# Thinning of the semaphore waits in the layer-2 (six-head attention) pipeline across the Vector, Scalar, Tensor and GpSimd engines

A Trainium2 kernel in raw Bass, reviewed for correctness before it was run.

## The reference

~~~python
import numpy as np
import jax
import jax.numpy as jnp
def _softmax(x, axis=-1):
    return jax.nn.softmax(x, axis=axis)
def _gelu(x):
    return jax.nn.gelu(x, approximate=True)
def _silu(x):
    return jax.nn.silu(x)
def _sigmoid(x):
    return jax.nn.sigmoid(x)
def _layernorm(x, axis=-1, eps=1e-05):
    m = jnp.mean(x, axis=axis, keepdims=True)
    v = jnp.var(x, axis=axis, keepdims=True)
    return (x - m) / jnp.sqrt(v + eps)
def _scatter_add(tgt, idx, src, axis=0):
    return tgt.at[idx].add(src)
def _segment_sum(src, seg, n):
    return jax.ops.segment_sum(src, seg, n)
kernel_name = 'mk_gnn_resnorm_d4_gnn_r16_d47cf1'
def setup_inputs(seed: int=0):
    np.random.seed(seed)
    _w = jnp.asarray
    def _rec_inputs():
        import jax
        import jax.numpy as jnp
        _gk = jax.random.key(seed)
        x = -0.000202 + 1 * jax.random.normal(jax.random.fold_in(_gk, 1), (6250, 64), jnp.float32)
        _s = jax.random.randint(jax.random.fold_in(_gk, 2), (50000,), 0, 6250, jnp.int32)
        _d = jax.random.randint(jax.random.fold_in(_gk, 3), (50000,), 0, 6250, jnp.int32)
        _loop = jnp.arange(6250, dtype=jnp.int32)
        src = jnp.concatenate([_s, _d, _loop])
        dst = jnp.concatenate([_d, _s, _loop])
        _o = jnp.argsort(dst, stable=True)
        src = src[_o]
        dst = dst[_o]
        edge_type_16 = jax.random.randint(jax.random.fold_in(_gk, 13), (106250,), 0, 16, jnp.int32)
        edge_type_8 = jax.random.randint(jax.random.fold_in(_gk, 14), (106250,), 0, 8, jnp.int32)
        return (x, src, dst, edge_type_16, edge_type_8)
    x, src, dst, edge_type_16, edge_type_8 = _rec_inputs()
    def _L0_gnn_setup():
        import jax, jax.numpy as jnp
        import numpy as np
        N_NODES = 6250
        N_EDGES = 62500
        D_IN = 64
        D_OUT = 64
        N_RELS = 16
        key = jax.random.key(seed)
        k1, k2, k3, k4, k5 = jax.random.split(key, 5)
        feat = jax.random.normal(k1, (N_NODES, D_IN), dtype=jnp.float32)
        weight = jax.random.normal(k2, (N_RELS, D_IN, D_OUT), dtype=jnp.float32) * 0.05
        src = jax.random.randint(k3, (N_EDGES,), 0, N_NODES)
        dst = jax.random.randint(k4, (N_EDGES,), 0, N_NODES)
        etypes = jax.random.randint(k5, (N_EDGES,), 0, N_RELS)
        return {'feat': feat, 'weight': weight, 'src': src, 'dst': dst, 'etypes': etypes}
    _L0_gnn_all = _L0_gnn_setup()
    _L0_gnn_in = {k: v for k, v in _L0_gnn_all.items() if k in ('weight',)}
    del _L0_gnn_all
    def _L1_gnn_setup():
        import jax, jax.numpy as jnp
        import numpy as np
        N_NODES = 3125
        N_EDGES = 50000
        FEAT_DIM = 64
        key = jax.random.key(seed)
        k1, k2, k3 = jax.random.split(key, 3)
        x = jax.random.normal(k1, (N_NODES, FEAT_DIM), dtype=jnp.float32)
        beta = jnp.ones((1,), dtype=jnp.float32)
        row_index = jnp.sort(jax.random.randint(k2, (N_EDGES,), 0, N_NODES, dtype=jnp.int32))
        col_index = jax.random.randint(k3, (N_EDGES,), 0, N_NODES, dtype=jnp.int32)
        return {'x': x, 'beta': beta, 'row_index': row_index, 'col_index': col_index}
    _L1_gnn_all = _L1_gnn_setup()
    _L1_gnn_in = {k: v for k, v in _L1_gnn_all.items() if k in ('beta',)}
    del _L1_gnn_all
    def _L2_gnn_setup():
        import jax, jax.numpy as jnp
        import numpy as np
        N = 3125
        E = 50000
        H = 6
        F_IN = 64
        F_OUT = 64
        NEG_SLOPE = 0.2
        key = jax.random.key(seed)
        k1, k2, k3, k4, k5 = jax.random.split(key, 5)
        x = jax.random.normal(k1, (N, F_IN), jnp.float32)
        edge_idx = jax.random.randint(k2, (2, E), 0, N, dtype=jnp.int64)
        scale = 1.0 / np.sqrt(F_IN)
        W_l = jax.random.normal(k3, (F_IN, H * F_OUT), jnp.float32) * scale
        W_r = jax.random.normal(k4, (F_IN, H * F_OUT), jnp.float32) * scale
        att = jax.random.normal(k5, (H, F_OUT), jnp.float32) * scale
        bias = jnp.zeros((F_OUT,), jnp.float32)
        return {'x': x, 'edge_idx': edge_idx, 'W_l': W_l, 'W_r': W_r, 'att': att, 'bias': bias}
    _L2_gnn_all = _L2_gnn_setup()
    _L2_gnn_in = {k: v for k, v in _L2_gnn_all.items() if k in ('W_l', 'W_r', 'att', 'bias')}
    del _L2_gnn_all
    def _L3_gnn_setup():
        import jax, jax.numpy as jnp
        import numpy as np
        N_NODES = 6250
        N_EDGES = 100000
        IN_FEAT = 64
        OUT_FEAT = 64
        NUM_RELS = 8
        NUM_BASES = 2
        key = jax.random.key(seed)
        k_feat, k_w, k_c, k_lw, k_src, k_dst, k_et = jax.random.split(key, 7)
        feat = jax.random.normal(k_feat, (N_NODES, IN_FEAT), dtype=jnp.float32)
        bound = 1.0 / np.sqrt(IN_FEAT)
        W = jax.random.uniform(k_w, (NUM_BASES, IN_FEAT, OUT_FEAT), dtype=jnp.float32, minval=-bound, maxval=bound)
        coeff = jax.random.normal(k_c, (NUM_RELS, NUM_BASES), dtype=jnp.float32)
        h_bias = jnp.zeros((OUT_FEAT,), dtype=jnp.float32)
        loop_weight = jax.random.normal(k_lw, (IN_FEAT, OUT_FEAT), dtype=jnp.float32) * (1.0 / np.sqrt(IN_FEAT))
        src = jax.random.randint(k_src, (N_EDGES,), 0, N_NODES, dtype=jnp.int32)
        dst = jax.random.randint(k_dst, (N_EDGES,), 0, N_NODES, dtype=jnp.int32)
        etypes = jax.random.randint(k_et, (N_EDGES,), 0, NUM_RELS, dtype=jnp.int32)
        return {'feat': feat, 'W': W, 'coeff': coeff, 'h_bias': h_bias, 'loop_weight': loop_weight, 'src': src, 'dst': dst, 'etypes': etypes}
    _L3_gnn_all = _L3_gnn_setup()
    _L3_gnn_in = {k: v for k, v in _L3_gnn_all.items() if k in ('W', 'coeff', 'h_bias', 'loop_weight')}
    del _L3_gnn_all
    return {'x': x, 'src': src, 'dst': dst, 'edge_type_16': edge_type_16, 'edge_type_8': edge_type_8, 'L0_gnn_weight': _L0_gnn_in['weight'], 'L1_gnn_beta': _L1_gnn_in['beta'], 'L2_gnn_W_l': _L2_gnn_in['W_l'], 'L2_gnn_W_r': _L2_gnn_in['W_r'], 'L2_gnn_att': _L2_gnn_in['att'], 'L2_gnn_bias': _L2_gnn_in['bias'], 'L3_gnn_W': _L3_gnn_in['W'], 'L3_gnn_coeff': _L3_gnn_in['coeff'], 'L3_gnn_h_bias': _L3_gnn_in['h_bias'], 'L3_gnn_loop_weight': _L3_gnn_in['loop_weight']}
def reference(x, src, dst, edge_type_16, edge_type_8, L0_gnn_weight, L1_gnn_beta, L2_gnn_W_l, L2_gnn_W_r, L2_gnn_att, L2_gnn_bias, L3_gnn_W, L3_gnn_coeff, L3_gnn_h_bias, L3_gnn_loop_weight):
    import jax
    import jax.numpy as jnp
    def _L0_gnn_ref(feat, weight, src, dst, etypes):
        import jax, jax.numpy as jnp
        import numpy as np
        N_NODES = 6250
        N_EDGES = 62500
        D_IN = 64
        D_OUT = 64
        N_RELS = 16
        h = feat[src]
        n_rels = weight.shape[0]
        e, d_out = (h.shape[0], weight.shape[2])
        def step(m, rw):
            r, w_r = rw
            mask = jnp.where(etypes == r, 1.0, 0.0).astype(h.dtype)
            m = m + mask[:, None] * (h @ w_r)
            return (m, None)
        m0 = jnp.zeros((e, d_out), dtype=h.dtype)
        m, _ = jax.lax.scan(step, m0, (jnp.arange(n_rels), weight))
        out = jax.ops.segment_sum(m, dst, num_segments=feat.shape[0])
        return out
    def _L1_gnn_ref(x, beta, row_index, col_index):
        import jax, jax.numpy as jnp
        import numpy as np
        N_NODES = 3125
        N_EDGES = 50000
        FEAT_DIM = 64
        N = x.shape[0]
        eps = 1e-08
        xn = x * jax.lax.rsqrt(jnp.sum(x * x, axis=-1, keepdims=True) + eps)
        att = beta[0] * jnp.sum(xn[row_index] * xn[col_index], axis=-1)
        m = jax.ops.segment_max(att, row_index, num_segments=N)
        m = jnp.where(jnp.isfinite(m), m, 0.0)
        e = jnp.exp(att - m[row_index])
        denom = jax.ops.segment_sum(e, row_index, num_segments=N)
        alpha = e / jnp.maximum(denom[row_index], 1e-16)
        out = jax.ops.segment_sum(alpha[:, None] * x[col_index], row_index, num_segments=N)
        return out
    def _L2_gnn_ref(x, edge_idx, W_l, W_r, att, bias):
        import jax, jax.numpy as jnp
        import numpy as np
        N = 3125
        E = 50000
        H = 6
        F_IN = 64
        F_OUT = 64
        NEG_SLOPE = 0.2
        n = x.shape[0]
        loops = jnp.arange(n, dtype=edge_idx.dtype)
        src = jnp.concatenate([edge_idx[0], loops])
        dst = jnp.concatenate([edge_idx[1], loops])
        gl = (x @ W_l).reshape(n, H, F_OUT)
        gr = (x @ W_r).reshape(n, H, F_OUT)
        s = jax.nn.leaky_relu(gl[src] + gr[dst], NEG_SLOPE)
        e = jnp.einsum('ehf,hf->eh', s, att)
        m = jax.ops.segment_max(e, dst, num_segments=n)
        p = jnp.exp(e - m[dst])
        denom = jax.ops.segment_sum(p, dst, num_segments=n)
        alpha = p / (denom[dst] + 1e-16)
        msg = alpha[:, :, None] * gl[src]
        out = jax.ops.segment_sum(msg, dst, num_segments=n)
        out = out.mean(axis=1) + bias
        return jax.nn.selu(out)
    def _L3_gnn_ref(feat, W, coeff, h_bias, loop_weight, src, dst, etypes):
        import jax, jax.numpy as jnp
        import numpy as np
        N_NODES = 6250
        N_EDGES = 100000
        IN_FEAT = 64
        OUT_FEAT = 64
        NUM_RELS = 8
        NUM_BASES = 2
        n_nodes, in_feat = feat.shape
        num_bases = coeff.shape[1]
        out_feat = W.shape[-1]
        msg = coeff[etypes][:, :, None] * feat[src][:, None, :]
        agg = jax.ops.segment_sum(msg, dst, num_segments=n_nodes)
        h = agg.reshape(n_nodes, num_bases * in_feat) @ W.reshape(num_bases * in_feat, out_feat)
        h = h + h_bias
        h = h + feat @ loop_weight
        return h
    edge_index = jnp.stack([src, dst])
    x = _layernorm(x + _L0_gnn_ref(x, L0_gnn_weight, src, dst, edge_type_16), axis=-1)
    x = _layernorm(x + _L1_gnn_ref(x, L1_gnn_beta, src, dst), axis=-1)
    x = _layernorm(x + _L2_gnn_ref(x, edge_index, L2_gnn_W_l, L2_gnn_W_r, L2_gnn_att, L2_gnn_bias), axis=-1)
    x = _layernorm(x + _L3_gnn_ref(x, L3_gnn_W, L3_gnn_coeff, L3_gnn_h_bias, L3_gnn_loop_weight, src, dst, edge_type_8), axis=-1)
    return x
_drawn_inputs = setup_inputs
def setup_inputs(seed=0):
    import zlib
    import numpy as np
    out = dict(_drawn_inputs(seed))
    spreads = {'L2_gnn_bias': (0.0, 0.1), 'L3_gnn_h_bias': (0.0, 0.295)}
    factors = {}
    for name, (base, spread) in spreads.items():
        noise = np.random.default_rng([zlib.crc32(name.encode()), seed]).standard_normal(out[name].shape)
        drawn = base * np.exp(spread * noise) if base else spread * noise
        out[name] = jnp.asarray(drawn.astype(out[name].dtype))
    for name, factor in factors.items():
        out[name] = (out[name] * factor).astype(out[name].dtype)
    return out
~~~

## The kernel before

This version passed the check below.

Parts that the change does not touch are left out, as marked.

~~~python
import math
from contextlib import ExitStack
import concourse.bass as bass
from concourse import mybir
P = 128
D = 64
N = 6250
NL = 49
NN = P * NL
E = 106250
NC = 832
EP = P * NC
CH = 16
NCH = NC // CH
R0 = 16
R3 = 8
NBS = 2
H = 6
HW = H * 65
RW = HW + H
R1 = 65 + D
BIG = 1e30
SKIP = 200000.0
GN = 7
NG = NL // GN
NB = (NN + 511) // 512
HV = 4
NX = 6
N1 = 5
NGR = CH // 4
FR = 5
N0 = 8
RA = 4
LAM, ALP = 1.0507009873554805, 1.6732632423543772
HF = ((1999, 8), (1361, 9), (1733, 7), (1117, 10), (1871, 6), (1553, 9))
TWINS = [(a_, b_) for a_ in range(len(HF)) for b_ in range(a_)]
NPR = len(TWINS)
# ... lines 38 to 49 left out
def gathered_before(L, b):
    late = sum(16 * CH // 2 for n in (N0, N1)[0:L] if b == (NCH - 1) % n)
    return sum(16 * CH // h * len(range(b // h, NCH, n)) for n, h in ((N0, 1), (N1, 1), (NX, 2), (4, 1))[0:L] if b // h < n) - late
def stored_before(L, b):
    late = sum(m for l, (m, n) in enumerate(((16, N0), (16, 3), (48, 2))[0:L]) if b == (NCH - 1) % n)
    return sum(16 * len(range(b, NCH, n)) for n in (N0, 3, 2, 3)[0:L] if b < n) + late
# ... lines 56 to 59 left out
def build(nc, x, src, dst, et16, et8, w0, beta, wl, wr, att, bias2, w3, coeff, hbias, loopw, out):
# ... lines 61 to 63 left out
    ALU = mybir.AluOpType
    ACT = mybir.ActivationFunctionType
    AX = mybir.AxisListType.X
    def dram(name, shape, dt=F32):
        return nc.dram_tensor(name, shape, dt).ap()
# ... lines 69 to 79 left out
    with ExitStack() as ctx:
# ... lines 81 to 89 left out
        names += ["gx", "cx", "st", "sc", "co", "cf"]
        names += [f"g_{i}" for i in range(2 * NX)] + [f"s_{i}" for i in range(N0)]
        names += [f"ys{i}" for i in range(4)] + [f"nod_{i}" for i in range(2)]
        S = {n: ctx.enter_context(nc.semaphore("k_" + n)) for n in names}
        def sb(name, shape, dt=F32):
            return ctx.enter_context(nc.sbuf_tensor(name, shape, dt))
# ... lines 96 to 101 left out
        X = sb("X", [P, NL, D])
        R = sb("R", [P, NL, D])
# ... lines 104 to 108 left out
        KH = sb("KH", [P, P])
        LOH = sb("LOH", [P, NL])
# ... lines 111 to 123 left out
        WB = sb("WB", [P, D])
        LW = sb("LW", [P, 2, D])
        WLR = sb("WLR", [P, H * D])
        WS = sb("WS", [D, H * D])
# ... lines 128 to 141 left out
        ARENA = 38400
        AR = sb("AR", [P, ARENA])
# ... lines 144 to 154 left out
        PS = [ctx.enter_context(nc.psum_tensor(f"ps{i}", [P, 512], F32)) for i in range(8)]
        def load(e, o, i, sem):
            e.dma_start(o, i, allow_slow_non_contiguous=True).then_inc(S[sem], 16)
        def gather(o, table, idx, sem):
            g.indirect_dma_start(out=o, out_offset=None, in_=table,
                                 in_offset=bass.IndirectOffsetOnAxis(ap=idx, axis=0)).then_inc(S[sem], 16)
        def scatter(table, i, idx, sem):
            g.indirect_dma_start(out=table, out_offset=bass.IndirectOffsetOnAxis(ap=idx, axis=0), in_=i, in_offset=None,
                                 bounds_check=EP - 1, oob_is_err=False).then_inc(S[sem], 16)
        def chunk_view(st, c):
# ... lines 165 to 171 left out
        AF = AR[:, 0:NC * 2].bitcast(I32)
# ... lines 173 to 182 left out
        dlo = arena(4000, NC).bitcast(I32)
        pf, cont, key, df_, eqn, inv, pos, eqc = (sm[:, k:k + 1] for k in range(3, 11))
        dg = arena(6000, 2, P)
        ohh = arena(17400, CH * 98 // 2).bitcast(BF16).rearrange("p (j a) -> p j a", j=CH)
# ... lines 187 to 193 left out
        HS = arena(20000, len(HF), NC).bitcast(I32)
        HD = arena(20000 + len(HF) * NC, len(HF), NC).bitcast(I32)
# ... lines 196 to 199 left out
        IO = arena(5000, NN).bitcast(I32)
        CN = arena(5000 + NN, NN)
        JJ = arena(5000 + 2 * NN, NN)
        RR = arena(5000 + 3 * NN, NC, 4).bitcast(I32)
# ... lines 204 to 271 left out
        def masks_v(e, c, k):
            e.wait_ge(S["pl"], 5)
            c.then(lambda: v.tensor_copy(pf, pidx))
            c.up(v.tensor_copy(df_, Df[:, 0:1]))
            c.up(v.tensor_tensor(eqn, Df[:, NC - 1:NC], dnf, ALU.is_equal))
            c.then(lambda: v.tensor_scalar(inv, pf, 126.5, None, op0=ALU.is_lt))
            c.then(lambda: v.tensor_tensor(cont, eqn, inv, ALU.mult))
            c.then(lambda: v.tensor_scalar(key, Df[:, NC - 1:NC], 1.0, None, op0=ALU.add))
# ... lines 280 to 291 left out
            c.then(lambda: v.reduce_sum(eqc, scr, AX))
            c.then(lambda: v.tensor_scalar(pos, pf, float(NC), -1.0, op0=ALU.mult, op1=ALU.add))
            c.then(lambda: v.tensor_tensor(pos, pos, eqc, ALU.add))
            c.then(lambda: v.tensor_copy(fixg[:], pos))
# ... lines 296 to 329 left out
        def carries_v(e, c):
            c.hold()
            v.tensor_scalar(ramps, ident[:], pf, None, op0=ALU.mult).then_inc(S["tl"], 1)
            e.wait_ge(S["pmd"], 1)
            c.then(lambda: v.tensor_scalar(upto, PS[1][:, 2 * P:3 * P], float(NL), key, op0=ALU.mult, op1=ALU.is_le))
# ... lines 335 to 400 left out
        NBUF = 4
        GB = arena(13200, NBUF, CH * D)
# ... lines 403 to 422 left out
        def gates0_a(e, i):
            c, j0, n = UN0[i]
            e.wait_ge(S["init"], 13)
            if n == CH and i >= 2:
                e.wait_ge(S["sc"], scans_upto(UN0, D, i - 1))
# ... lines 428 to 456 left out
        def linear_chunk_g(e, tab, idx, c):
            b = c % N0
            buf = ring0(c)
            if c >= N0:
                e.wait_ge(S[f"s_{b}"], 16 * (c // N0))
                if c - N0 + 1 < FR:
                    e.wait_ge(S["lin0"], lin_at(c - N0 + 1, 0))
                elif c - N0 + 1 == FR:
                    e.wait_ge(S["st"], 1)
            for j in range(CH):
# ... lines 467 to 474 left out
        def linear_chunk_v(e, c):
            buf, prev = ring0(c), ring0(c - 1)
            e.wait_ge(S["rc"], 24 * (c + 1))
            for j in range(CH):
                if c == 0 and j == 0:
                    continue
                if c or j > 1:
                    e.wait_ge(S["lin0"], lin_at(c, j) - 1)
                v.scalar_tensor_tensor(out=buf[:, j, :], in0=buf[:, j - 1, :] if j else prev[:, CH - 1, :],
                                       scalar=gf[:, c * CH + j:c * CH + j + 1], in1=buf[:, j, :],
                                       op0=ALU.mult, op1=ALU.add).then_inc(S["lin0"], 1)
        def linear_chunk_y(e, st, c):
            if c < FR:
                e.wait_ge(S["lin0"], lin_at(c, CH - 1))
                load(e, columns_view(st, c * CH, CH), ring0(c).rearrange("p j d -> p (j d)"), f"s_{c % N0}")
            for i, (cu, j0, n) in enumerate(UN0):
                if cu == c:
                    e.wait_ge(S["co"], i + 1)
                    load(e, columns_view(st, c * CH + j0, n), ring0(c)[:, j0:j0 + n, :].rearrange("p j d -> p (j d)"),
                         f"s_{c % N0}")
        Tl0 = t0v(len(UN0) - 1)[:, :, CH // 2 - 1]
        Z0 = arena(20000, 2, CH * RA * D)
        zT0 = arena(28192, 2, 1024)
        WAB = arena(30300, 2, RA * D)
# ... lines 499 to 502 left out
        YB = ((4, 5), (6, 1))
# ... lines 504 to 571 left out
        def stored_all(e, L, n):
            more = (16, 16, 48, 16)[L]
            for b in range(n):
                e.wait_ge(S[f"s_{b}"], stored_before(L, b) + 16 * len(range(b, NCH, n)) + (more if b == (NCH - 1) % n else 0))
        def node_gathers(L, q, NBt, st):
            nb = NBt[:, q % 2, :].rearrange("p (l d) -> p l d", l=GN)
# ... lines 578 to 690 left out
        def gates1_a(e, c):
            if c >= 3:
                e.wait_ge(S["sc"], raised("sc", 1) + 3 * (c - 2))
            else:
                e.wait_ge(S["init"], 16)
            gates_a(gx1(c), c * CH, CH).then_inc(S["gx"], 1)
        def summed1_a(e, c):
            e.wait_ge(S["sc"], raised("sc", 1) + 3 * (c + 1))
            if c >= 3:
                e.wait_ge(S[f"s_{c % 3}"], stored_before(1, c % 3) + 16 * (c // 3))
            n = CH // 2 if c == NCH - 1 else CH
            Sv = S1[:, c % 3, :].rearrange("p (j d) -> p j d", j=CH)
# ... lines 703 to 746 left out
        def soft1(e, c, i):
# ... lines 748 to 758 left out
            if i <= 1:
                m = v.tensor_tensor(TM1[:, :, 32 * i:32 * i + 32], Gv[:, :, 32 * i:32 * i + 32],
                                    xf1(c, i).rearrange("p d j -> p j d"), ALU.mult)
            elif i == 2:
                m = v.reduce_sum(e1, TM1, AX)
            elif i == 3:
                m = v.tensor_tensor(e1, e1, Gv[:, :, D], ALU.mult)
            elif i == 4:
                m = v.tensor_tensor_scan(mf1, Bn[:, c * CH:(c + 1) * CH], e1, Sp[:, CH - 1, 65:66] if c else -BIG,
                                         ALU.add, ALU.max)
            elif i == 5:
                m = v.tensor_tensor_scan(m1[:, ::-1], Bn[:, c * CH + 1:(c + 1) * CH + 1][:, ::-1], mf1[:, ::-1],
                                         -BIG, ALU.add, ALU.max)
            elif i == 6:
                m = v.tensor_tensor(pe_[:, 0:CH], e1, m1, ALU.subtract)
            elif i == 7:
                m = v.scalar_tensor_tensor(out=pe_[:, CH:CH + 1], in0=Sp[:, CH - 1, 65:66], scalar=Bn[:, c * CH:c * CH + 1],
                                           in1=m1[:, 0:1], op0=ALU.add, op1=ALU.subtract)
            else:
                if c >= 3:
                    e.wait_ge(S[f"s_{c % 3}"], stored_before(1, c % 3) + 16 * (c // 3))
                m = v.tensor_copy(Sv[:, :, 65], m1)
            m.then_inc(S["q1"], 1)
# ... lines 782 to 815 left out
        KE = arena(15400, P)
        LOE = arena(15600, NL)
# ... lines 818 to 823 left out
        def ends_v(e, c):
            c.hold()
            v.tensor_scalar(ramp1, ident[:], pf, None, op0=ALU.mult).then_inc(S["el"], 1)
            c.then(lambda: v.tensor_tensor(ke, df_, inv, ALU.subtract))
            e.wait_ge(S["ep"], 1)
# ... lines 829 to 853 left out
        def layer1_v(e):
            for bank in (5, 6, 7):
                v.memset(PS[bank][:], 0.0).then_inc(S["init"], 1)
            ends_v(e, vc)
            for i in range(4):
# ... lines 859 to 902 left out
        def layer1_y(e):
            for c in range(NCH):
                e.wait_ge(S["q1"], q1_at(c + 1))
                n = CH // 2 if c == NCH - 1 else CH
                for j in range(0, CH, n):
                    e.wait_ge(S["co"], raised("co", 1) + c + 1 + j // n)
                    load(e, columns_view(s1, c * CH + j, n), S1[:, c % 3, j * 66:(j + n) * 66], f"s_{c % 3}")
        def mend_tiles(heads, base):
            aw = heads * 65
# ... lines 912 to 919 left out
        def mend_max_v(e, c, L, Tl, heads, base, i):
# ... lines 921 to 931 left out
            if i < nb:
                k_ = min(3, heads - 3 * i)
                c.then(lambda: v.tensor_tensor(mk[:, 3 * i:3 * i + k_, :], PS[i][:, 0:k_ * P].rearrange("p (a b) -> p a b", b=P),
                                               bc(msk[:].unsqueeze(1), [P, k_, P]), ALU.add))
            elif i == nb:
                c.then(lambda: v.tensor_reduce(res, mk, AX, ALU.max))
            else:
                c.hold()
                v.tensor_tensor(mseg, ml, mseg, ALU.subtract).then_inc(S["mv"], 1)
        def mend_soft_v(e, c, L, Tl, heads, base):
            aw = heads * 65
            fr, dgm, mk, Ts, mseg, mc, Mx, w1, w2 = mend_tiles(heads, base)
            e.wait_ge(*((S["co"], raised("co", 2)) if L == 1 else (S["t2"], NC - 1)))
            e.wait_ge(S["ma"], 3 * L - 2)
            Tv = Tl[:, 0:aw].rearrange("p (h d) -> p h d", h=heads)
# ... lines 947 to 992 left out
        WP = arena(30000, 2, 3 * P)
        VP = arena(30800, 2, 32)
# ... lines 995 to 1041 left out
        def own_e_t(e, u):
# ... lines 1043 to 1053 left out
            if u:
                e.wait_ge(S["or"], u)
            for i in range(n):
                m = t.transpose(PS[7][:, i * P:(i + 1) * P], eto[:, u % 2, i * P:(i + 1) * P], ident[:])
            m.then_inc(S["of"], 1)
        def own_e_a(e, u):
            w_ = (4 - u % 2) * P
            e.wait_ge(S["oe"], u + 1)
            if u >= 2:
                e.wait_ge(S["of"], u - 1)
            s.copy(eto[:, u % 2, 0:w_], PS[6][:, 0:w_]).then_inc(S["ofo"], 1)
        def own_r_v(e, u):
            q, hf = divmod(u, 2)
            n = 4 - hf
            view = PS[7][:, 0:n * P].rearrange("p (i t x) -> p i x t", i=n, t=4)[:, :, 0:H, :]
            cols = slice(q * GN + hf, q * GN + hf + 2 * n - 1, 2)
            e.wait_ge(S["of"], u + 1)
            v.reduce_sum(es[:, cols, :], view, AX).then_inc(S["or"], 1)
        XS = arena(0, NX, CH * P)
        xi2 = arena(12300, P)
        S2 = arena(13312, 2, CH * RW)
        XT2 = arena(25984, 6, 512)
        RL2 = arena(29056, 5, 3 * 512)
        eb = arena(36736, H, CH)
        mf2 = arena(36832, H, CH)
        mb2 = arena(36928, H, CH)
        Bb = arena(37024, H * CH + 1)
        Bf = Bb[:, 0:H * CH].rearrange("p (h j) -> p h j", h=H)
        pf2 = arena(37216, 2, H * (CH + 1))
        pw2 = PS[5][:, 0:H * (CH + 1)]
        tmp2 = PS[5][:, 112:112 + HW].rearrange("p (h d) -> p h d", h=H)
        ETs = arena(37810, 512)
        logits = PS[7][:].rearrange("p (i q x) -> p x q i", i=4, q=4)[:, 0:H]
        B2 = 4 * CH * P
        T2 = S2[:, (NCH - 1) % 2, :].rearrange("p (j d) -> p j d", j=CH)[:, CH - 1, :]
        def xsv(c):
            return XS[:, c % NX, :].rearrange("p (j d) -> p j d", j=CH)
        def s2v(c):
            return S2[:, c % 2, :].rearrange("p (j d) -> p j d", j=CH)
        def p2v(c):
            return pf2[:, c % 2, 0:H * CH].rearrange("p (h j) -> p h j", h=H)
        def q2_at(c):
            return 6 * c - 2 if c else 0
        def p2_end(c):
            return 9 * c + 8
        def g2_chunk(e, c, general):
            for j in range(CH):
                if c >= NX and j % 2 == 0:
                    e.wait_ge(S["p2"], p2_end(c - NX) - 7 + j // 2)
                    e.wait_ge(S["ap"], 33 * (c - NX) + 1 + 2 * (j + 2))
                sem = f"g_{2 * (c % NX) + j // 8}"
                gather(xsv(c)[:, j, :], xt2, Si[:, c * CH + j:c * CH + j + 1], "to" if general else sem)
            if general:
                e.wait_ge(S["to"], 16 * CH * (NCH + c + 1))
                for j in range(CH):
                    gather(xsv(c)[:, j, D:P], xd, Dd[:, c * CH + j:c * CH + j + 1], f"g_{2 * (c % NX) + j // 8}")
        def fill2(e, c, j):
            cur, prv = xsv(c), xsv(c - 1)
            if j % 8 == 0:
                k = 2 * (c % NX) + j // 8
                e.wait_ge(S[f"g_{k}"], gathered_before(2, k) + 8 * CH * (c // NX + 1))
            if c == 0 and j == 0:
                e.wait_ge(S["xdi"], 32)
                v.tensor_copy(cur[:, 0, D:P], xi2[:, 0:D]).then_inc(S["f2"], 1)
                return
            e.wait_ge(S["f2"], 16 * c + j)
            v.copy_predicated(cur[:, j, D:P], bc(gi[:, c * CH + j:c * CH + j + 1], [P, D]),
                              cur[:, j - 1, D:P] if j else prv[:, CH - 1, D:P]).then_inc(S["f2"], 1)
        def pt_t(e, u):
            c, q = divmod(u, NGR)
            if q % 2 == 0:
                e.wait_ge(S["f2"], 16 * c + 4 * q + 8)
            if u >= 2:
                e.wait_ge(S["at"], u - 1)
            for i in range(4):
                m = t.transpose(PS[u % 2][:, i * P:(i + 1) * P], xsv(c)[:, 4 * q + i, :], ident[:])
            m.then_inc(S["pt"], 1)
        def pt_a(e, u):
            e.wait_ge(S["pt"], u + 1)
            if u >= 6:
                e.wait_ge(S["pe"], (u - 6) // NGR + 1)
            s.copy(XT2[:, u % 6, :], PS[u % 2][:]).then_inc(S["at"], 1)
        def pm_t(e, u, ch):
            k = 3 * u + ch
            if ch == 0:
                e.wait_ge(S["at"], u + 1)
            if k >= 3:
                e.wait_ge(S["ar"], k - 2)
            t.matmul(PS[2 + k % 3][:], WLR[:, ch * P:(ch + 1) * P], XT2[:, u % 6, :], start=True, stop=True).then_inc(S["pm"], 1)
        def pm_a(e, u, ch):
            k = 3 * u + ch
            e.wait_ge(S["pm"], k + 1)
            if ch == 0 and u >= 5:
                e.wait_ge(S["pe"], (u - 5) // NGR + 1)
            s.activation(RL2[:, u % 5, ch * 512:(ch + 1) * 512], PS[2 + k % 3][:], ACT.Relu).then_inc(S["ar"], 1)
        def pe_t(e, c, ch):
            if ch == 0 and c:
                e.wait_ge(S["ae"], c)
            for q in range(NGR):
                u = c * NGR + q
                e.wait_ge(S["ar"], 3 * u + 3)
                w_, m_ = (A8[:, ch, :], RL2[:, u % 5, ch * 512:(ch + 1) * 512]) if ch < 3 else (Vm[:], XT2[:, u % 6, :])
                m = t.matmul(PS[6][32 * q:32 * q + 32, :], w_, m_, start=(ch == 0), stop=(ch == 3))
            if ch == 3:
                m.then_inc(S["pe"], 1)
        def pe_a(e, c):
            e.wait_ge(S["pe"], c + 1)
            if c:
                e.wait_ge(S["pf"], c)
            s.copy(ETs, PS[6][:]).then_inc(S["ae"], 1)
        def pf_t(e, c):
            e.wait_ge(S["ae"], c + 1)
            if c:
                e.wait_ge(S["q2"], q2_at(c - 1) + (5 if c > 1 else 4))
            for i in range(4):
                m = t.transpose(PS[7][:, i * P:(i + 1) * P], ETs[:, i * P:(i + 1) * P], ident[:])
            m.then_inc(S["pf"], 1)
        def pf_a(e, c):
            e.wait_ge(S["pf"], c + 1)
            s.copy(eb.rearrange("p h (q i) -> p h q i", q=4), logits).then_inc(S["ab"], 1)
        def chunk2_t(e, c):
            for q in range(NGR):
                u = c * NGR + q
                pt_t(e, u)
                if u == 0:
                    continue
                for ch in range(3):
                    pm_t(e, u - 1, ch)
                    if c and q == 1:
                        pe_t(e, c - 1, ch)
                if c and q == 1:
                    pe_t(e, c - 1, 3)
                    pf_t(e, c - 1)
        def chunk2_a(e, c, i):
            q, k = divmod(i, 4)
            if i == 16:
                if c:
                    pe_a(e, c - 1)
                return
            if i == 17:
                if c:
                    pf_a(e, c - 1)
                return
            u = c * NGR + q
            if k == 0:
                pt_a(e, u)
            elif u:
                pm_a(e, u - 1, k - 1)
        A_ORDER = (0, 1, 2, 3, 4, 5, 6, 7, 16, 17, 8, 9, 10, 11, 12, 13, 14, 15)
        def soft2(e, c, i):
            Sp = s2v(c - 1)
            pq = pf2[:, c % 2, H * CH:H * CH + H]
            if c == 0 and i in (1, 5):
                return
            n = q2_at(c) + (i - 1 if c == 0 and i else i)
            if n:
                e.wait_ge(S["q2"], n)
            if i == 0:
                e.wait_ge(S["ab"], c + 1)
                e.wait_ge(S["init"], 17)
                if c:
                    e.wait_ge(S["am"], c)
                m = v.tensor_copy(Bf[:, :, 1:CH], bc(Bn[:, c * CH + 1:(c + 1) * CH].unsqueeze(1), [P, H, CH - 1]))
            elif i == 1:
                m = v.scalar_tensor_tensor(out=eb[:, :, 0], in0=Sp[:, CH - 1, HW:], scalar=Bn[:, c * CH:c * CH + 1],
                                           in1=eb[:, :, 0], op0=ALU.add, op1=ALU.max)
            elif i == 2:
                m = v.tensor_tensor_scan(mf2.rearrange("p h j -> p (h j)"), Bf.rearrange("p h j -> p (h j)"),
                                         eb.rearrange("p h j -> p (h j)"), -BIG, ALU.add, ALU.max)
            elif i == 3:
                m = v.tensor_tensor_scan(mb2.rearrange("p h j -> p (h j)")[:, ::-1], Bb[:, 1:][:, ::-1],
                                         mf2.rearrange("p h j -> p (h j)")[:, ::-1], -BIG, ALU.add, ALU.max)
            elif i == 4:
                m = v.tensor_tensor(p2v(c).rearrange("p h (q i) -> p h q i", q=4), logits,
                                    mb2.rearrange("p h (q i) -> p h q i", q=4), ALU.subtract)
            else:
                m = v.scalar_tensor_tensor(out=pq, in0=Sp[:, CH - 1, HW:], scalar=Bn[:, c * CH:c * CH + 1],
                                           in1=mb2[:, :, 0], op0=ALU.add, op1=ALU.subtract)
            m.then_inc(S["q2"], 1)
        def exp2_a(e, c):
            n_ = H * (CH + 1) if c else H * CH
            e.wait_ge(S["q2"], q2_at(c + 1))
            if c:
                e.wait_ge(S["p2"], p2_end(c - 1))
            s.activation(pw2[:, 0:n_], pf2[:, c % 2, 0:n_], ACT.Exp).then_inc(S["ax"], 1)
            s.activation(pf2[:, c % 2, 0:n_], pf2[:, c % 2, 0:n_], ACT.Exp).then_inc(S["ax"], 1)
            if c >= 2:
                e.wait_ge(S[f"s_{c % 2}"], stored_before(2, c % 2) + 16 * (c // 2))
            if c >= 2:
                e.wait_ge(S["p2"], p2_end(c - 2) + 1)
            s.copy(s2v(c)[:, :, HW:].rearrange("p j h -> p h j"), mb2).then_inc(S["am"], 1)
        def carry2(e, c):
            pq = pw2[:, H * CH:H * CH + H]
            e.wait_ge(S["ax"], 2 * c + 1)
            e.wait_ge(S["t2"], 16 * c - 1)
            v.tensor_tensor(tmp2, s2v(c - 1)[:, CH - 1, 0:HW].rearrange("p (h d) -> p h d", h=H),
                            bc(pq.unsqueeze(2), [P, H, 65]), ALU.mult).then_inc(S["p2"], 1)
        def px2(e, c, k):
            n = HV
            cols = slice(2 * k, 2 * k + 2)
            pe_ = pw2[:, 0:H * CH].rearrange("p (h j) -> p j h", h=H)
            if k == 0:
                e.wait_ge(S["ax"], 2 * c + 1)
                if c >= 2:
                    e.wait_ge(S[f"s_{c % 2}"], stored_before(2, c % 2) + 16 * (c // 2))
            v.tensor_tensor(s2v(c)[:, cols, 0:n * 65].rearrange("p j (h d) -> p j h d", h=n)[:, :, :, 0:D],
                            bc(xsv(c)[:, cols, 0:D].unsqueeze(2), [P, 2, n, D]),
                            bc(pe_[:, cols, 0:n].unsqueeze(3), [P, 2, n, D]), ALU.mult).then_inc(S["p2"], 1)
        def px2_a(e, c, i):
            Sv, pe_ = s2v(c), p2v(c)
            if i == 0:
                if c >= 2:
                    e.wait_ge(S[f"s_{c % 2}"], stored_before(2, c % 2) + 16 * (c // 2))
                    e.wait_ge(S["p2"], p2_end(c - 2) + 1)
                e.wait_ge(S["ax"], 2 * c + 2)
                s.copy(Sv[:, :, 0:HW].rearrange("p j (h d) -> p j h d", h=H)[:, :, :, D].rearrange("p j h -> p h j"),
                       pe_).then_inc(S["ap"], 1)
                return
            j, h = divmod(i - 1, H - HV)
            h += HV
            s.activation(Sv[:, j, h * 65:h * 65 + D], xsv(c)[:, j, 0:D], ACT.Copy, scale=pe_[:, h, j:j + 1]).then_inc(S["ap"], 1)
        def step2(e, c, j):
            if c == 0 and j == 0:
                return
            Sv = s2v(c)
            if j % 2 == 0 or (c == 0 and j == 1):
                e.wait_ge(S["p2"], p2_end(c) - 7 + j // 2)
            e.wait_ge(S["ap"], 33 * c + 1 + 2 * (j + 1))
            if c or j > 1:
                e.wait_ge(S["t2"], 16 * c + j - 1)
            if j == 0:
                m = v.tensor_tensor(Sv[:, 0, 0:HW], Sv[:, 0, 0:HW], tmp2.rearrange("p h d -> p (h d)"), ALU.add)
            else:
                m = v.scalar_tensor_tensor(out=Sv[:, j, 0:HW], in0=Sv[:, j - 1, 0:HW],
                                           scalar=gf[:, c * CH + j:c * CH + j + 1], in1=Sv[:, j, 0:HW],
                                           op0=ALU.mult, op1=ALU.add)
            m.then_inc(S["t2"], 1)
        def layer2_v(e):
            vc.hold()
            v.memset(Bb, -BIG).then_inc(S["init"], 1)
            for c in range(4):
                for j in range(CH):
                    fill2(e, c, j)
            for i in range(6):
                soft2(e, 0, i)
            for c in range(NCH):
                if c:
                    carry2(e, c)
                px2(e, c, 0)
                for j in range(CH):
                    if c + 4 < NCH:
                        fill2(e, c + 4, j)
                    step2(e, c, j)
                    if j % 2 == 0 and j + 2 < CH:
                        px2(e, c, j // 2 + 1)
                    if c + 1 < NCH and j >= CH - 8 and j - (CH - 8) < 6:
                        soft2(e, c + 1, j - (CH - 8))
                    if c == NCH - 1 and j < 13:
                        if j == 0:
                            e.wait_ge(S["am"], NCH)
                        mend_max_v(e, vc, 2, T2, H, B2, j)
        def layer2_a(e):
            for c in range(2):
                for i in A_ORDER:
                    chunk2_a(e, c, i)
            exp2_a(e, 0)
            at = 0
            for n, i in enumerate(A_ORDER):
                chunk2_a(e, 2, i)
                while at * 18 < (n + 1) * 33:
                    px2_a(e, 0, at)
                    at += 1
            for c in range(NCH - 1):
                if c == NCH - 3:
                    for ch in range(3):
                        pm_a(e, NCH * NGR - 1, ch)
                exp2_a(e, c + 1)
                at = 0
                for n, i in enumerate(A_ORDER):
                    if c + 3 < NCH:
                        chunk2_a(e, c + 3, i)
                    elif c == NCH - 3 and n in (7, 9):
                        (pe_a if n == 7 else pf_a)(e, NCH - 1)
                    while at * 18 < (n + 1) * 33:
                        px2_a(e, c + 1, at)
                        at += 1
        def layer2_t(e):
            for c in range(NCH):
                chunk2_t(e, c)
            for ch in range(3):
                pm_t(e, NCH * NGR - 1, ch)
            for ch in range(4):
                pe_t(e, NCH - 1, ch)
# ... lines 1347 to 1352 left out
        def layer2_y(e):
            for c in range(NCH):
                e.wait_ge(S["am"], c + 1)
                n = CH // 4 if c == NCH - 1 else CH
                for j in range(0, CH, n):
                    e.wait_ge(S["t2"], 16 * c + j + n - 1)
                    load(e, columns_view(s2, c * CH + j, n), S2[:, c % 2, j * RW:(j + n) * RW], f"s_{c % 2}")
        N2 = arena(13312, 2, GN * RW)
        U = arena(20200, 2, GN * H * D)
        TU = arena(28400, GN, H * D)
# ... lines 1363 to 1365 left out
        RO = arena(36000, GN, D)
        KW, KF, HT = 10, 9, 3
# ... lines 1368 to 1422 left out
        UB = [(b0, min(4, 3 * GN - b0)) for b0 in range(0, 3 * GN, 4)]
# ... lines 1424 to 1507 left out
        def gates3_a(e, i):
            c, j0, n = UN3[i]
            e.wait_ge(S["init"], 20 if n == CH else 21)
            if n == CH and i >= 2:
                e.wait_ge(S["sc"], raised("sc", 3) + scans_upto(UN3, W3, i - 1))
            gates_a(gx3(i), c * CH + j0, n).then_inc(S["gx"], 1)
        def summed3_a(e, i):
            c, j0, n = UN3[i]
            e.wait_ge(S["sc"], raised("sc", 3) + scans_upto(UN3, W3, i + 1))
            if c >= 3:
                e.wait_ge(S[f"s_{c % 3}"], stored_before(3, c % 3) + 16 * (c // 3))
            s.copy(s3v(c)[:, j0:j0 + n, :], sum3(i).rearrange("p x j -> p j x")).then_inc(S["co"], 1)
        def weight3_v(e, i, k):
# ... lines 1521 to 1525 left out
            if k == 0:
                m = v.tensor_tensor(oh, bc(E8[:, at:at + n].unsqueeze(2), [P, n, R3]),
                                    bc(rel.unsqueeze(1), [P, n, R3]), ALU.is_equal)
            elif k == 1:
                m = v.tensor_tensor(pr.rearrange("p b (j r) -> p b j r", r=R3), bc(oh.unsqueeze(1), [P, NBS, n, R3]),
                                    bc(cov.unsqueeze(2), [P, NBS, n, R3]), ALU.mult)
# ... lines 1532 to 1576 left out
        def basis_chunk_y(e, i):
            c, j0, n = UN3[i]
            e.wait_ge(S["co"], raised("co", 3) + i + 1)
            load(e, columns_view(s3, c * CH + j0, n), s3v(c)[:, j0:j0 + n, :].rearrange("p j d -> p (j d)"), f"s_{c % 3}")
        def turn3_t(e, q):
            if q:
# ... lines 1583 to 1672 left out
        def _(e):
# ... lines 1674 to 1695 left out
            load(e, WB[:], w3.rearrange("b i o -> (b i) o"), "wts")
            e.wait_ge(S["init"], 9)
            for hf in range(2):
                load(e, LW[hf * D:hf * D + D, hf, :], loopw, "wts")
# ... lines 1700 to 1702 left out
            load(e, attb.rearrange("p h o -> p (h o)"), attf.partition_broadcast(P), "wts")
            e.wait_ge(S["init"], 8)
            load(e, s0[EP:EP + 1, :], zr1[0:1, 0:D], "zrow")
            load(e, s3[EP:EP + 1, :], zrow[0:1, 0:NBS * D], "zrow")
            load(e, s1[EP:EP + 1, :], zr1[:], "zrow")
            load(e, s2[EP:EP + 1, :], zrow[:], "zrow")
            e.wait_ge(S["init"], 4)
            for c in range(NCH):
                if c == FR + 38:
# ... lines 1712 to 1735 left out
            with e.If(oneway2 != 0):
                e.wait_ge(S["xt"], 64 * NG)
                e.wait_ge(S["or"], 2 * NG)
                exchange_y(e, 2, X)
            layer2_y(e)
# ... lines 1741 to 1768 left out
        def _(e):
            e.wait_ge(S["init"], 1)
            g.affine_select(out=ident[:], in_=ones[:], compare_op=ALU.is_equal, fill=0.0, base=0, pattern=[[-1, P]],
                            channel_multiplier=1).then_inc(S["pl"], 1)
# ... lines 1773 to 1830 left out
        def _(e):
# ... lines 1832 to 1880 left out
            own_e_a(e, 2 * NG - 1)
            e.wait_ge(S["or"], 2 * NG)
            s.preload_act_table_set("natural_log_exp_and_others")
            layer2_a(e)
# ... lines 1885 to 1915 left out
        def twin_v(e, i):
# ... lines 1917 to 1935 left out
            if i == 0:
                vc.then(lambda: v.tensor_tensor(hj, Si[:], Dd[:], ALU.is_equal))
            elif i == 1:
                vc.then(lambda: v.tensor_tensor(hj, hj, gf[:], ALU.add))
            elif i == 2:
                vc.then(lambda: v.tensor_scalar(hj, hj, 0.5, None, op0=ALU.is_lt))
            elif i == 3:
                vc.then(lambda: v.reduce_sum(acc[:, NPR:NPR + 1], hj[:, 1:NC], AX))
        @block.vector
        def _(e):
            for c in (vc, rc, xc, n0c, n1c, n3c, wvc, fc, tuc):
                c.e = e
            v.memset(ones[:], 1.0).then_inc(S["init"], 1)
            v.memset(W0[0:D, R0 * D:], 0.0).then_inc(S["init"], 1)
            v.memset(W0[D:P, 0:R0 * D], 0.0).then_inc(S["init"], 1)
            v.memset(zt, 0.0).then_inc(S["init"], 1)
            v.memset(zrow[:], 0.0).then_inc(S["init"], 1)
            e.wait_ge(S["init"], 5)
            v.memset(zrow[0:1, HW:], -BIG).then_inc(S["init"], 1)
            v.memset(zr1[:], 0.0).then_inc(S["init"], 1)
            e.wait_ge(S["init"], 7)
            v.memset(zr1[0:1, 65:66], -BIG).then_inc(S["init"], 1)
            v.memset(LW[:], 0.0).then_inc(S["init"], 1)
            e.wait_ge(S["si"], 16)
            v.tensor_scalar(Si[:], Si[:], -1.0, float(NN - 1), op0=ALU.mult, op1=ALU.add).then_inc(S["sx"], 1)
# ... lines 1961 to 1999 left out
            for bank in (2, 3, 4, 5):
                v.memset(PS[bank][:], 0.0).then_inc(S["init"], 1)
            masks_v(e, vc, 0)
            carries_v(e, vc)
# ... lines 2004 to 2070 left out
            n1c.hold()
            e.wait_ge(S["or"], 2 * NG)
            oneway2 = e.value_load(flag[0:1, 1:2])
            with e.If(oneway2 != 0):
# ... lines 2075 to 2098 left out
            for bank in (5, 6, 1):
                v.memset(PS[bank][:], 0.0).then_inc(S["init"], 1)
            for k in range(3):
                weight3_v(e, 0, k)
            for i, (c, j0, n) in enumerate(UN3):
# ... lines 2104 to 2106 left out
                if c == 8 + NG:
                    v.memset(PS[3][:], 0.0).then_inc(S["init"], 1)
            vc.hold()
            e.wait_ge(S["sc"], raised("sc", 3) + scans_upto(UN3, W3, len(UN3)))
# ... lines 2111 to 2116 left out
        def _(e):
            e.wait_ge(S["init"], 3)
            e.wait_ge(S["bad"], 1)
            t.matmul(PS[0][:, 0:1], ones[:], bad, start=True, stop=True).then_inc(S["pbad"], 1)
# ... lines 2121 to 2166 left out
            own_e_t(e, 2 * NG - 1)
            e.wait_ge(S["or"], 2 * NG)
            oneway2 = e.value_load(flag[0:1, 1:2])
            with e.If(oneway2 != 0):
# ... lines 2171 to 2184 left out
_INS = ["x", "src", "dst", "edge_type_16", "edge_type_8", "L0_gnn_weight", "L1_gnn_beta", "L2_gnn_W_l", "L2_gnn_W_r",
        "L2_gnn_att", "L2_gnn_bias", "L3_gnn_W", "L3_gnn_coeff", "L3_gnn_h_bias", "L3_gnn_loop_weight"]
def kernel(**inputs):
# ... lines 2188 to 2192 left out
    for name in _INS:
        a = np.ascontiguousarray(inputs[name])
        if name == "x":
            a = np.concatenate([np.zeros((NN - N, D), a.dtype), a[::-1]])
        elif name == "dst":
            a = np.concatenate([np.full((EP - E,), N, a.dtype), a[::-1], np.zeros((NC,), a.dtype)])
        elif name == "src":
            a = np.concatenate([np.full((EP - E,), N, a.dtype), a[::-1]])
        elif name in ("edge_type_16", "edge_type_8"):
            a = np.concatenate([np.zeros((EP - E,), a.dtype), a[::-1]])
        arrays["in_" + name] = a
        args.append(nc.dram_tensor("in_" + name, a.shape, mybir.dt.from_np(a.dtype), kind="ExternalInput").ap())
    args.append(nc.dram_tensor("out_0", (NN, D), mybir.dt.float32, kind="ExternalOutput").ap())
# ... lines 2206 to 2209 left out
~~~

## The change

The change removes or merges waits in the layer-2 chunk pipeline that other waits already imply. It relies on each compute engine finishing its instructions in program order, so a wait on a later increment of an engine also covers that engine's earlier work. Gathers now watch `t2` alone. The fills and steps on the Vector engine share one `t2` wait, the Tensor engine takes its `at` ordering from `ar`, and the Scalar engine takes its `p2` and `pf` ordering from `q2` and `pe`. No arithmetic, buffer or instruction order changes.

~~~diff
--- before.py
+++ after.py
@@ -1098,10 +1098,9 @@
             return 9 * c + 8
         def g2_chunk(e, c, general):
             for j in range(CH):
                 if c >= NX and j % 2 == 0:
-                    e.wait_ge(S["p2"], p2_end(c - NX) - 7 + j // 2)
-                    e.wait_ge(S["ap"], 33 * (c - NX) + 1 + 2 * (j + 2))
+                    e.wait_ge(S["t2"], 16 * (c - NX) + j + 1)
                 sem = f"g_{2 * (c % NX) + j // 8}"
                 gather(xsv(c)[:, j, :], xt2, Si[:, c * CH + j:c * CH + j + 1], "to" if general else sem)
             if general:
                 e.wait_ge(S["to"], 16 * CH * (NCH + c + 1))
@@ -1115,52 +1114,56 @@
             if c == 0 and j == 0:
                 e.wait_ge(S["xdi"], 32)
                 v.tensor_copy(cur[:, 0, D:P], xi2[:, 0:D]).then_inc(S["f2"], 1)
                 return
-            e.wait_ge(S["f2"], 16 * c + j)
+            if c < 4:
+                e.wait_ge(S["f2"], 16 * c + j)
+            elif j % 2 and (c > 4 or j > 1):
+                e.wait_ge(S["t2"], 16 * (c - 4) + j - 1)
+            else:
+                e.wait_ge(S["f2"], 16 * c + j)
             v.copy_predicated(cur[:, j, D:P], bc(gi[:, c * CH + j:c * CH + j + 1], [P, D]),
                               cur[:, j - 1, D:P] if j else prv[:, CH - 1, D:P]).then_inc(S["f2"], 1)
         def pt_t(e, u):
             c, q = divmod(u, NGR)
             if q % 2 == 0:
                 e.wait_ge(S["f2"], 16 * c + 4 * q + 8)
-            if u >= 2:
-                e.wait_ge(S["at"], u - 1)
+            if u == 2:
+                e.wait_ge(S["at"], 1)
             for i in range(4):
                 m = t.transpose(PS[u % 2][:, i * P:(i + 1) * P], xsv(c)[:, 4 * q + i, :], ident[:])
             m.then_inc(S["pt"], 1)
         def pt_a(e, u):
             e.wait_ge(S["pt"], u + 1)
-            if u >= 6:
+            if u >= 6 and u % NGR == 2:
                 e.wait_ge(S["pe"], (u - 6) // NGR + 1)
             s.copy(XT2[:, u % 6, :], PS[u % 2][:]).then_inc(S["at"], 1)
         def pm_t(e, u, ch):
             k = 3 * u + ch
-            if ch == 0:
-                e.wait_ge(S["at"], u + 1)
+            if ch == 0 and u == 0:
+                e.wait_ge(S["at"], 1)
             if k >= 3:
                 e.wait_ge(S["ar"], k - 2)
             t.matmul(PS[2 + k % 3][:], WLR[:, ch * P:(ch + 1) * P], XT2[:, u % 6, :], start=True, stop=True).then_inc(S["pm"], 1)
         def pm_a(e, u, ch):
             k = 3 * u + ch
             e.wait_ge(S["pm"], k + 1)
-            if ch == 0 and u >= 5:
+            if ch == 0 and u >= 5 and u % NGR == 1:
                 e.wait_ge(S["pe"], (u - 5) // NGR + 1)
             s.activation(RL2[:, u % 5, ch * 512:(ch + 1) * 512], PS[2 + k % 3][:], ACT.Relu).then_inc(S["ar"], 1)
         def pe_t(e, c, ch):
-            if ch == 0 and c:
-                e.wait_ge(S["ae"], c)
+            if ch == 0:
+                if c:
+                    e.wait_ge(S["ae"], c)
+                e.wait_ge(S["ar"], 3 * NGR * (c + 1))
             for q in range(NGR):
                 u = c * NGR + q
-                e.wait_ge(S["ar"], 3 * u + 3)
                 w_, m_ = (A8[:, ch, :], RL2[:, u % 5, ch * 512:(ch + 1) * 512]) if ch < 3 else (Vm[:], XT2[:, u % 6, :])
                 m = t.matmul(PS[6][32 * q:32 * q + 32, :], w_, m_, start=(ch == 0), stop=(ch == 3))
             if ch == 3:
                 m.then_inc(S["pe"], 1)
         def pe_a(e, c):
             e.wait_ge(S["pe"], c + 1)
-            if c:
-                e.wait_ge(S["pf"], c)
             s.copy(ETs, PS[6][:]).then_inc(S["ae"], 1)
         def pf_t(e, c):
             e.wait_ge(S["ae"], c + 1)
             if c:
@@ -1205,15 +1208,14 @@
             pq = pf2[:, c % 2, H * CH:H * CH + H]
             if c == 0 and i in (1, 5):
                 return
             n = q2_at(c) + (i - 1 if c == 0 and i else i)
-            if n:
+            if i > 1:
                 e.wait_ge(S["q2"], n)
             if i == 0:
                 e.wait_ge(S["ab"], c + 1)
-                e.wait_ge(S["init"], 17)
-                if c:
-                    e.wait_ge(S["am"], c)
+                if c == 0:
+                    e.wait_ge(S["init"], 17)
                 m = v.tensor_copy(Bf[:, :, 1:CH], bc(Bn[:, c * CH + 1:(c + 1) * CH].unsqueeze(1), [P, H, CH - 1]))
             elif i == 1:
                 m = v.scalar_tensor_tensor(out=eb[:, :, 0], in0=Sp[:, CH - 1, HW:], scalar=Bn[:, c * CH:c * CH + 1],
                                            in1=eb[:, :, 0], op0=ALU.add, op1=ALU.max)
@@ -1232,16 +1234,12 @@
             m.then_inc(S["q2"], 1)
         def exp2_a(e, c):
             n_ = H * (CH + 1) if c else H * CH
             e.wait_ge(S["q2"], q2_at(c + 1))
-            if c:
-                e.wait_ge(S["p2"], p2_end(c - 1))
             s.activation(pw2[:, 0:n_], pf2[:, c % 2, 0:n_], ACT.Exp).then_inc(S["ax"], 1)
             s.activation(pf2[:, c % 2, 0:n_], pf2[:, c % 2, 0:n_], ACT.Exp).then_inc(S["ax"], 1)
             if c >= 2:
                 e.wait_ge(S[f"s_{c % 2}"], stored_before(2, c % 2) + 16 * (c // 2))
-            if c >= 2:
-                e.wait_ge(S["p2"], p2_end(c - 2) + 1)
             s.copy(s2v(c)[:, :, HW:].rearrange("p j h -> p h j"), mb2).then_inc(S["am"], 1)
         def carry2(e, c):
             pq = pw2[:, H * CH:H * CH + H]
             e.wait_ge(S["ax"], 2 * c + 1)
@@ -1252,20 +1250,18 @@
             n = HV
             cols = slice(2 * k, 2 * k + 2)
             pe_ = pw2[:, 0:H * CH].rearrange("p (h j) -> p j h", h=H)
             if k == 0:
-                e.wait_ge(S["ax"], 2 * c + 1)
+                if c == 0:
+                    e.wait_ge(S["ax"], 1)
                 if c >= 2:
                     e.wait_ge(S[f"s_{c % 2}"], stored_before(2, c % 2) + 16 * (c // 2))
             v.tensor_tensor(s2v(c)[:, cols, 0:n * 65].rearrange("p j (h d) -> p j h d", h=n)[:, :, :, 0:D],
                             bc(xsv(c)[:, cols, 0:D].unsqueeze(2), [P, 2, n, D]),
                             bc(pe_[:, cols, 0:n].unsqueeze(3), [P, 2, n, D]), ALU.mult).then_inc(S["p2"], 1)
         def px2_a(e, c, i):
             Sv, pe_ = s2v(c), p2v(c)
             if i == 0:
-                if c >= 2:
-                    e.wait_ge(S[f"s_{c % 2}"], stored_before(2, c % 2) + 16 * (c // 2))
-                    e.wait_ge(S["p2"], p2_end(c - 2) + 1)
                 e.wait_ge(S["ax"], 2 * c + 2)
                 s.copy(Sv[:, :, 0:HW].rearrange("p j (h d) -> p j h d", h=H)[:, :, :, D].rearrange("p j h -> p h j"),
                        pe_).then_inc(S["ap"], 1)
                 return
@@ -1275,13 +1271,13 @@
         def step2(e, c, j):
             if c == 0 and j == 0:
                 return
             Sv = s2v(c)
-            if j % 2 == 0 or (c == 0 and j == 1):
-                e.wait_ge(S["p2"], p2_end(c) - 7 + j // 2)
+            if j == 0 or (c == 0 and j == 1):
+                e.wait_ge(S["p2"], p2_end(c) - 7)
+            elif j % 2 == 0 or c + 4 >= NCH:
+                e.wait_ge(S["t2"], 16 * c + j - 1)
             e.wait_ge(S["ap"], 33 * c + 1 + 2 * (j + 1))
-            if c or j > 1:
-                e.wait_ge(S["t2"], 16 * c + j - 1)
             if j == 0:
                 m = v.tensor_tensor(Sv[:, 0, 0:HW], Sv[:, 0, 0:HW], tmp2.rearrange("p h d -> p (h d)"), ALU.add)
             else:
                 m = v.scalar_tensor_tensor(out=Sv[:, j, 0:HW], in0=Sv[:, j - 1, 0:HW],
~~~

## The check

The check is the build for the chip, then a run in the instruction-level simulator with its race detector on. The run must end, and the outputs must be finite and agree with the reference within bounds. The ways it can end:

A. it passes
B. a data race: two accesses to the same memory (SBUF, PSUM or DRAM) that nothing orders, a PSUM bank conflict among them
C. a semaphore race: a wait that different increments can meet, or an increment or clear that is not ordered with a wait and can change what the wait sees
D. deadlock or hang: instructions wait on each other for ever, whether the build finds the cycle, the simulator stops, or the run times out
E. NaN or inf turns up in an output or on the way
F. wrong values: finite, but they differ from the reference by more than the check allows
G. a read of memory that was never written or still holds another tile's data, or an access out of bounds
H. the build refuses the kernel: no space, an operand or instruction that the hardware rules do not allow, or a check of the builder such as low-precision accumulation
I. the chip stops the program with an error

## The review, before the run

The arithmetic is untouched, so the question is whether each dropped wait is implied by one that remains. Counts used: `step2(c,j)` brings `t2` to 16c+j. `px2(c,k)` brings `p2` to 9c+1+k and `carry2(c)` brings it to 9c. NCH is 52.

**PS[5] (`pw2`, `tmp2`): least trusted.** `exp2_a(c)` writes `pw2` on Scalar while `px2(c-1,k)` reads it on Vector. The wait on `p2_end(c-1)` is gone. What remains is `q2_at(c+1)`, met by `soft2(c,5)` at j=13 of chunk c-1. The last reader, `px2(c-1,7)`, is issued at j=12, before `soft2(c,4)` and `soft2(c,5)`. Vector does not touch PS[5] again until `carry2(c)`, which waits `ax` 2c+1. The order holds if a later Vector increment implies that earlier Vector work is finished. The skill's PSUM page calls the Vector and Scalar queues strict FIFO. The passing version already used this for the Tensor engine, where only the last of four transposes carries `then_inc`.

**`fill2`/`step2` on Vector.**
- An odd `fill2(c,j)` waits `t2` 16(c-4)+j-1, which is `step2(c-4,j-1)`, issued after `fill2(c,j-1)`. The missing `step2(0,0)` is handled: c=4, j=1 keeps `f2`.
- An odd `step2(c,j)` drops its own `t2` wait only when c+4 < NCH. There `fill2(c+4,j)` has just waited the same value. For c=0, j=1 it waits `p2` 1.
- An even j>0 waits `t2` 16c+j-1. `px2(c,j//2)` is issued before `step2(c,j-1)`, so it is covered. At j=0, `p2` 9c+1 covers `carry2` and `px2(c,0)`, and `carry2` already waited `t2` 16c-1.

**XS reuse.** `g2_chunk` waits `t2` 16(c-6)+j+1. That step itself waited `ap` 33(c-6)+1+2(j+2), so the Scalar reads of columns j and j+1 are done, and `px2(c-6,j//2)` is earlier on Vector. The transposes are behind `ab`. There is no cycle: `fill2(c)` runs during chunk c-4, after `step2(c-6,15)`.

**PS[0]/PS[1] and XT2.** Scalar order is `pt_a(u)`, then `pm_a(u-1,0..2)`.
- Before `pt_t(u)`, `pm_t(u-2,2)` waited `ar` 3u-6, which is `pm_a(u-3,2)`, after `pt_a(u-2)`. For u=3 this is `ar` 3, after `pt_a(1)`. For u=2 the explicit `at` 1 stays.
- `pm_t(u,0)` waits `ar` 3u-2, which is `pm_a(u-1,0)`, after `pt_a(u)`.
- (u-6)//4 changes only at u%4==2, and (u-5)//4 only at u%4==1, so the thinned `pe` waits sit at every change.
- `pe_t` waits `ar` 12(c+1) at ch 0, the maximum of the old per-q waits.

**ETs.** `pe_a(c)` waits `pe` c+1, raised by `pe_t(c,3)`. On the Tensor engine this comes after `pf_t(c-1)`, which was issued one chunk earlier. The skill's tensor page says matmuls complete in program order.

**`soft2`.**
- The dropped `am` wait protected `mb2` and `Sp[..., HW:]`. `ab` c+1 comes from `pf_a(c)`, which is behind `exp2_a(c-1)` on Scalar in every iteration: `pf_a(1)` follows `exp2_a(0)`, and `pf_a(51)` follows `exp2_a(50)`.
- Overwriting `Bf` at i=0 is safe. `pf_t(c)` waited `q2` through `soft2(c-1,4)` (4 for c=1), and `ab` carries that to Vector.
- i=1 does not use `Bf`. i=2 waits for both.

**S2 reuse.** `exp2_a(c)` keeps the store wait and precedes `px2_a(c)` on Scalar. `carry2(c-1)` was waited for by `step2(c-1,0)`, before `soft2(c,*)`.

**Other checks.**
- `px2` for c≥1 follows `carry2`, which waits `ax` 2c+1.
- PS[6] keeps `ae`, and PS[7] keeps `ab`/`q2`.
- Each changed semaphore has increments from one engine only, and no total changes.
- At the tail, `ar` 624 orders all Scalar copies before the Tensor engine uses PS[0] and PS[1] again.
- No shape, dtype or allocation changes.

The remaining risk is a race detector that wants an explicit increment for each Vector or Scalar instruction.

A 86%, B 9%, C 1%, D 1.5%, E 0.3%, F 1.2%, G 0.5%, H 0.3%, I 0.2%
Forecast: A

## The result

The version passed the check.

## An earlier try

An earlier version of this change failed with a data race:

~~~text
RaceCondition: Single-core race (core 0)
READ(AR) without proper synchronization with prior op WRITE(AR) which is DVE instruction #2052, but this READ is only synchronized with DVE instructions through #2050.
Prior Instruction I-56594 : DVE CopyPredicated wait:S[k_f2]>=64 out=[dt.float32@AR_set+8256:[[38400, 128], [1, 64]]] in=[dt.int32@gf_set+64:[[832, 128], [0, 64]], dt.float32@AR_set+8128:[[38400, 128], [1, 64]]]  update:S[k_f2]++1
Current Instruction I-56597 : DVE CopyPredicated wait:S[k_t2]>=0 out=[dt.float32@AR_set+8384:[[38400, 128], [1, 64]]] in=[dt.int32@gf_set+65:[[832, 128], [0, 64]], dt.float32@AR_set+8256:[[38400, 128], [1, 64]]]  update:S[k_f2]++1
~~~

From that version to this one:

~~~diff
--- before.py
+++ after.py
@@ -1111,19 +1111,19 @@
             if j % 8 == 0:
                 k = 2 * (c % NX) + j // 8
                 e.wait_ge(S[f"g_{k}"], gathered_before(2, k) + 8 * CH * (c // NX + 1))
             if c == 0 and j == 0:
                 e.wait_ge(S["xdi"], 32)
                 v.tensor_copy(cur[:, 0, D:P], xi2[:, 0:D]).then_inc(S["f2"], 1)
                 return
             if c < 4:
                 e.wait_ge(S["f2"], 16 * c + j)
-            elif j % 2:
+            elif j % 2 and (c > 4 or j > 1):
                 e.wait_ge(S["t2"], 16 * (c - 4) + j - 1)
             else:
                 e.wait_ge(S["f2"], 16 * c + j)
             v.copy_predicated(cur[:, j, D:P], bc(gi[:, c * CH + j:c * CH + j + 1], [P, D]),
                               cur[:, j - 1, D:P] if j else prv[:, CH - 1, D:P]).then_inc(S["f2"], 1)
         def pt_t(e, u):
             c, q = divmod(u, NGR)
             if q % 2 == 0:
                 e.wait_ge(S["f2"], 16 * c + 4 * q + 8)
~~~

## Which parts matter

Each of these was run through the same check:

- the change without its part at lines 1102 to 1119 (from `e.wait_ge(S["p2"], p2_end(c - NX) - 7 + j // 2)`) of the kernel before: failed with a data race ("RaceCondition: Single-core race (core 0) / READ(AR) without proper synchronization with prior op WRITE(AR) which is DVE instruction #2057, but this READ is only synchronized with DVE instructions through #2056. / Prior Instruction I-57341 : DVE TensorScalarPtr wait:S[k_ap]>=7 out=[dt.float32@AR_set+14104:[[38400, 128], [1, 390]]] in=[dt.float32@AR_set+13708:[[38400, 128], [1, 390]], dt.float32@gf_set+2:[[832, 128], [1, 1]], dt.float32@AR_set+14104:[[38400, 128], [1, 390]]] op0=AluOpType.mult reverse0=False op1=AluOpType.add reverse1=False apply_transpose")
- the change without its part at lines 1126 to 1139 (from `if u >= 2:`) of the kernel before: passed the check
- the change without its part at lines 1256 to 1283 (from `e.wait_ge(S["ax"], 2 * c + 1)`) of the kernel before: passed the check

## Why

The dropped waits hold because another wait still reaches the same point. On Vector this uses the rule the detector's messages follow: a reader is synchronized with one engine "through" an instruction number, so a wait met by a later increment also covers that engine's earlier instructions. Program order alone does not count, as the earlier try shows.

**The fill chain.** An odd `fill2(c, j)` reads what `fill2(c, j-1)` wrote, and now waits `e.wait_ge(S["t2"], 16 * (c - 4) + j - 1)`. `step2` brings `t2` to 16c+j, so this value belongs to `step2(c-4, j-1)`, issued after `fill2(c, j-1)`. At c=4, j=1 the value is 0, since `step2(0, 0)` returns without an instruction. The earlier try printed exactly that: `wait:S[k_t2]>=0`, behind a writer waiting `S[k_f2]>=64`, which is `fill2(4, 0)`. The condition `(c > 4 or j > 1)` sends this one trip back to `f2`.

**The step chain.** An odd `step2(c, j)` with j > 1 or c > 0 has no `t2` wait of its own while `c + 4 < NCH`. It relies on `fill2(c + 4, j)`, issued just before, having waited for `step2(c, j-1)`.

The run with lines 1102 to 1119 left out bears out the dependence. There `fill2` waits on `f2` again, and the detector reports the output of a step waiting `S[k_ap]>=7`. 1+2(j+1)=7 gives j=2, and `gf_set+2` gives c=0. The reader is not printed; by the code it is `step2(0, 3)`. Counting from `px2(0, 0)` as #2051, `fill2(4, 2)` is #2056 and `step2(0, 2)` is #2057. That matches "through #2056".

The reverse is independent: with `px2`, `px2_a` and `step2` restored (lines 1256 to 1283), the check passes. In the last four chunks no fill is issued, and `c + 4 >= NCH` gives each odd step its own wait.

**Gathers into XS.** `e.wait_ge(S["t2"], 16 * (c - NX) + j + 1)` names `step2(c-6, j+1)`. That step waited `ap` 33(c-6)+1+2(j+2), the value the old gather wait had. One step fewer would leave the Scalar reads of column j+1 uncovered (not run).

**PS[5].** `exp2_a(c)` waits `q2_at(c + 1)`, raised by `soft2(c, 5)` at j=13 of chunk c-1. `px2(c-1, 7)` is issued at j=12, before it. Had that multiply been moved behind `soft2(c, 5)`, the Scalar write would race with it (not run).

**Tensor and Scalar.** `pm_t(u, 0)` waits `ar` 3u-2, which is `pm_a(u-1, 0)`, issued after `pt_a(u)`. The first trip has no `ar` wait, so `if ch == 0 and u == 0` is needed there; without it, XT2 could be read before its copy (not run). The thinned `pe` waits stand at u%4==2 and u%4==1, where their values change. Restoring lines 1126 to 1139 (`pt_t`, `pt_a` and `pm_t`) passed, so nothing else leans on the edits to those three functions.

**Not settled.** The edits to `pm_a`, `pe_t`, `pe_a`, `soft2` and `exp2_a` were not left out one by one; only the whole passing covers them.

## On a chip

The Trainium skill's "VectorE: DVE Perf Modes" reports stale same-engine reads on trn2 when no semaphore separates two Vector instructions, and says that a semaphore or one intervening Vector instruction removes them. Here a wait on a later Vector or Scalar increment stands for earlier results of that engine. The simulator accepts this, but no chip run is shown.

## The review in hindsight

The forecast was right. The deciding step was the `fill2`/`step2` list. It used the count of `t2` as 16c+j from the review's opening, noted that the missing `step2(0,0)` is handled by "c=4, j=1 keeps `f2`", and said that the odd steps drop their wait only where "`fill2(c+4,j)` has just waited the same value". The earlier try failed at the first spot, and the run with lines 1102 to 1119 left out failed at the second.

One support was thinner than it looked. The premise that a later Vector increment proves earlier work finished was rested on "the Vector and Scalar queues strict FIFO". That speaks of queue order, not of completion. The other ground given was better: the passing version already trusted one increment on the last of several instructions, though that example was on the Tensor engine. The closing line kept the premise open as the remaining risk, and the pass closes it for the simulator.

## What to carry to other kernels

When a wait is replaced by one on a later increment, write down which instruction brings the semaphore to that value, and check that it is a compute instruction (or a drain) issued after the compute access to be covered on the same engine, or, for another engine's access or a DMA's, that its engine had waited for that access by then. For a chip, check also what is known of the order in which that engine completes its instructions. Work out the value at the first trips: a wait for 0 orders nothing, and a skipped first instruction shifts the count. When an instruction borrows its ordering from a wait in another function, treat the two as one edit: here, restoring the fills' old wait made the steps race.
